# A change to a kernel

A Trainium2 kernel in raw Bass. Each change is traced through the code before it is run; then its result is given, and at the end why.

## The inputs

From the reference program:

~~~python
kernel_name = 'mk_gnn_ffn_d2_gnn_r32_bdd3d2'
~~~

The reference program's inputs, by name, type and shape:

~~~text
x: float32 [256, 512]
src: int32 [8192]
dst: int32 [8192]
L0_gnn_weight: float32 [512, 512]
L0_gnn_bias: float32 [512]
L0_ffn_g_w: float32 [64, 512]
L0_ffn_gate_bias: float32 [64]
L0_ffn_w1: float32 [66, 512, 64]
L0_ffn_w2: float32 [66, 64, 512]
L0_ffn_w3: float32 [66, 512, 64]
L1_gnn_W_l: float32 [512, 512]
L1_gnn_W_r: float32 [512, 512]
L1_gnn_b: float32 [512]
L1_ffn_ln_scale: float32 [512]
L1_ffn_ln_bias: float32 [512]
L1_ffn_shared_in_w: float32 [2048, 512]
L1_ffn_shared_out_w: float32 [512, 1024]
L1_ffn_shared_out_b: float32 [512]
L1_ffn_expert_in_w: float32 [2048, 512]
L1_ffn_expert_out_weight: float32 [8, 512, 1024]
L1_ffn_expert_out_bias: float32 [8, 512]
L1_ffn_group_gate_w: float32 [2, 512]
L1_ffn_expert_gate_w: float32 [8, 512]
L1_ffn_group_bias: float32 [2]
L1_ffn_expert_bias: float32 [8]
~~~

## The kernel

This version passes the check below. Parts that the changes do not touch are left out, as marked.

~~~python
from contextlib import ExitStack
import concourse.bass as bass
from concourse import mybir
F32 = mybir.dt.float32
F32R = mybir.dt.float32r
BF16 = mybir.dt.bfloat16
I32 = mybir.dt.int32
U32 = mybir.dt.uint32
ALU = mybir.AluOpType
ACT = mybir.ActivationFunctionType
AX = mybir.AxisListType
P = 128
TOKENS, FEATURES, EDGES = 256, 512, 8192
TILES = TOKENS // P
CHUNKS = FEATURES // P
EDGE_COLS = EDGES // P
LN_EPS = 1e-5
EXPERTS, TOP_K, PAIRS, ROUTED_PAIRS = 64, 6, 33, 32
UNITS, HIDDEN_CHUNKS, EXPERTS1, GROUPS = 16, 8, 8, 2
GATES1 = EXPERTS1 + GROUPS
SLOTS = 4
SLAB_W = 2048
PAIR_W = 1536
UNIT_W = 1024
GCN_SLAB = 0
PAIR_SLAB = 1
SAGE_R_SLAB = PAIR_SLAB + PAIRS
SAGE_L_SLAB = SAGE_R_SLAB + 1
IN_SLAB = SAGE_L_SLAB + 1
IN_SLABS = UNITS // 2
OUT_SLAB = IN_SLAB + IN_SLABS
OUT_SLABS = 2 + 2 * EXPERTS1
SLABS = OUT_SLAB + OUT_SLABS
HOT_COLS, HOT_BUFS = 4, 4
HOT_GROUPS = EDGE_COLS // HOT_COLS
HOT_ROUNDS = HOT_GROUPS // HOT_BUFS
LOOP_FIRST, LOOP_ROUNDS = 2, 7
LOOP_END = LOOP_FIRST + LOOP_ROUNDS * SLOTS
BIG = 1e30
def slab_width(s):
    return PAIR_W if PAIR_SLAB <= s < SAGE_R_SLAB else SLAB_W
def used_value(s):
    return s + 1 if s < IN_SLAB else s + 1 - IN_SLABS
def build(nc, x_in, src_in, dst_in, gcn_w_in, gcn_b_in, pairs_in, gates_in, gate_bias_in,
          sage_r_in, sage_l_in, sage_b_in, ln_scale_in, ln_bias_in, units_in, outs_in, out_bias_in,
          gate1_bias_in, out):
    with ExitStack() as ctx:
        def sb(name, shape, dt=F32):
            return ctx.enter_context(nc.sbuf_tensor(name, shape, dt))
        def sem(name):
            return ctx.enter_context(nc.semaphore(name))
        raw = [sb(f"raw{i}", [P, SLAB_W]) for i in range(SLOTS)]
# ... lines 53 to 58 left out
        sage_b = sb("sage_b", [P, FEATURES])
        gate_bias = sb("gate_bias", [P, EXPERTS])
        gate1_bias = sb("gate1_bias", [P, GATES1])
        out_bias = sb("out_bias", [EXPERTS1 + 1, FEATURES])
        ident = sb("ident", [P, P])
        diag = sb("diag", [P, TILES, TOKENS])
        iota_i = sb("iota_i", [P, TOKENS], I32)
        iota_b = sb("iota_b", [P, TOKENS, HOT_COLS], BF16)
        iota_f = sb("iota_f", [P, EXPERTS])
        minus_half = sb("minus_half", [P, TILES])
        pair_sel_f = sb("pair_sel_f", [4, P])
# ... lines 70 to 72 left out
        hot_slots = range(2, SLOTS)
        hot = [raw[slot][:].bitcast(BF16).rearrange("p (b e n j) -> p b e n j", e=2, n=TOKENS, j=HOT_COLS)[:, b]
               for slot in hot_slots for b in range(HOT_BUFS // len(hot_slots))]
        count_t = sb("count_t", [P, TILES, TOKENS])
        both_ways = sb("both_ways", [P, TILES, TOKENS])
# ... lines 78 to 93 left out
        stats = sb("stats", [P, TILES, 6])
        mean_var = sb("mean_var", [P, TILES, 2])
        var_eps = sb("var_eps", [P, TILES])
        rstd = sb("rstd", [P, TILES])
        top = sb("top", [P, TILES, 8])
        top_i = sb("top_i", [P, TILES, 8], U32)
        top_f = sb("top_f", [P, TILES, 8])
        neg_max = sb("neg_max", [P, TILES])
        exp_sum = sb("exp_sum", [P, TILES])
        exp_rec = sb("exp_rec", [P, TILES])
        probs = sb("probs", [P, TILES, EXPERTS])
        picked = sb("picked", [P, TILES, EXPERTS])
        replaced = sb("replaced", [P, TILES, EXPERTS])
        not_top = sb("not_top", [P, TILES, EXPERTS])
        comb = sb("comb", [P, TILES, EXPERTS])
        comb_parts = sb("comb_parts", [P, TILES, 2, EXPERTS], F32R)
        combT = sb("combT", [P, TOKENS], F32R)
        logits1 = sb("logits1", [P, TILES, GATES1])
        group_on = sb("group_on", [P, TILES, GROUPS])
        group_pen = sb("group_pen", [P, TILES, GROUPS])
        e1 = sb("e1", [P, TILES, EXPERTS1])
        p1 = sb("p1", [P, TILES, EXPERTS1])
        hits1 = sb("hits1", [P, TILES, 2, EXPERTS1])
        count1 = sb("count1", [P, TILES, P])
        count1T = sb("count1T", [EXPERTS1 + 1, TOKENS])
        comb1 = sb("comb1", [P, TILES, EXPERTS1])
        silu = [sb(f"silu{i}", [P, TOKENS]) for i in range(2)]
        glu = [sb(f"glu{i}", [P, TOKENS]) for i in range(2)]
        g = [sb(f"g{i}", [P, TOKENS]) for i in range(2)]
        g_hi = [sb(f"g_hi{i}", [P, TOKENS], F32R) for i in range(2)]
        g_lo = [sb(f"g_lo{i}", [P, TOKENS], F32R) for i in range(2)]
        hid = sb("hid", [P, 2 * UNITS * TOKENS], F32R)
        hid_hi, hid_lo = hid[:, 0:UNITS * TOKENS], hid[:, UNITS * TOKENS:]
        comb_rows = hid[0:4, 0:ROUTED_PAIRS * TOKENS]
        bank = [ctx.enter_context(nc.psum_tensor(f"bank{i}", [P, 512], F32)) for i in range(8)]
        y = bank[0:2]
        gate_ps = bank[2:4]
        up_ps = bank[4:6]
        misc = bank[6:8]
        pair_banks = [(gate_ps[0], up_ps[0]), (gate_ps[1], up_ps[1]), (y[0], y[1]), (misc[0], misc[1])]
        edges_in, x_in_s, consts_in = sem("edges_in"), sem("x_in"), sem("consts_in")
        raw_in = [sem(f"raw_in{i}") for i in range(SLOTS)]
# ... lines 136 to 151 left out
        comb_ready, comb_hi_done, comb_lo_done = sem("comb_ready"), sem("comb_hi_done"), sem("comb_lo_done")
        combT_ps, combT_ready, rows_in = sem("combT_ps"), sem("combT_ready"), sem("rows_in")
        up_ready, silu_done, glu_done = sem("up_ready"), sem("silu_done"), sem("glu_done")
        spread, g_done, g_hi_done, g_lo_done = sem("spread"), sem("g_done"), sem("g_hi_done"), sem("g_lo_done")
# ... lines 156 to 164 left out
        def tile_of(a, t):
            return a[:, :, t * P:(t + 1) * P]
        def low_wait(eng, s):
            eng.wait_ge(lo_done, s)
        @block.sync
        def _(sp):
            def load(slot, source, width):
                sp.dma_start(raw[slot][:, 0:width], source).then_inc(raw_in[slot], 16)
            sp.dma_start(edges_i[:, 0, :], src_in.rearrange("(p j) -> p j", p=P)).then_inc(edges_in, 16)
            sp.dma_start(edges_i[:, 1, :], dst_in.rearrange("(p j) -> p j", p=P)).then_inc(edges_in, 16)
# ... lines 175 to 217 left out
        def _(pool):
            chain = [0]
            def link(ins):
                chain[0] += 1
                ins.then_inc(pool_chain, 1)
                pool.wait_ge(pool_chain, chain[0])
# ... lines 224 to 230 left out
            def inverse_roots(n):
                for t in range(TILES):
                    pool.wait_ge(var_ready, TILES * (n - 1) + t + 1)
                    nc.gpsimd.tensor_tensor(rstd[:, t:t + 1], var_eps[:, t:t + 1], minus_half[:, t:t + 1],
                                            ALU.pow).then_inc(rstd_ready, 1)
            inverse_roots(1)
            pool.wait_ge(hi_done, GCN_SLAB + 1)
            nc.gpsimd.tensor_tensor(w_lo[0][:], raw[0][:], w_hi[0][:].bitcast(F32), ALU.subtract).then_inc(gcn_lo_done, 1)
            nc.gpsimd.tensor_copy(iota_f[:], iota_i[:, 0:EXPERTS]).then_inc(pool_const, 1)
            link(nc.gpsimd.memset(diag[:], 0.0))
            nc.gpsimd.affine_select(out=diag[:], in_=diag[:], compare_op=ALU.not_equal, fill=1.0, base=0,
# ... lines 242 to 263 left out
        def _(act):
            act.dma_start(gcn_b[:], gcn_b_in.partition_broadcast(P)).then_inc(consts_in, 16)
            act.wait_ge(pad_done, 1)
            act.dma_start(gates[:, :, 0:EXPERTS + GATES1], gates_in).then_inc(consts_in, 16)
            act.dma_start(gate_bias[:], gate_bias_in.partition_broadcast(P)).then_inc(consts_in, 16)
            act.dma_start(sage_b[:], sage_b_in.partition_broadcast(P)).then_inc(consts_in, 16)
            act.dma_start(gate1_bias[:], gate1_bias_in.partition_broadcast(P)).then_inc(consts_in, 16)
            act.dma_start(out_bias[:], out_bias_in).then_inc(consts_in, 16)
            def high(s, slot, width, used=None):
                act.wait_ge(raw_in[slot], (s - slot) * (16 // SLOTS) + 16)
                if used is not None:
                    act.wait_ge(slab_used, used)
                nc.scalar.activation(w_hi[slot][:, 0:width], raw[slot][:, 0:width], ACT.Copy).then_inc(hi_done, 1)
            def split_transposed(n):
                for t in range(TILES):
                    act.wait_ge(transposed, TILES * n + t + 1)
                    nc.scalar.activation(tile_of(zT_hi, t), misc[t][:].rearrange("p (c n) -> p c n", c=CHUNKS),
                                         ACT.Copy).then_inc(zT_hi_done, 1)
            def copy_logits(n):
                act.wait_ge(logitsT_ready, n)
                nc.scalar.activation(logitsT[:], misc[1][:, 0:TOKENS], ACT.Copy).then_inc(logitsT_copied, 1)
            high(0, 0, SLAB_W)
            split_transposed(0)
            act.wait_ge(consts_in, 16 * 6)
            nc.scalar.activation(gates_hi[:], gates[:], ACT.Copy).then_inc(gates_hi_done, 1)
            high(PAIR_SLAB, PAIR_SLAB, PAIR_W)
            for t in range(TILES):
                act.wait_ge(hot_used, HOT_GROUPS)
                nc.scalar.activation(count_t[:, t, :], gate_ps[t][:, 0:TOKENS], ACT.Copy).then_inc(count_copied, 1)
            for t, ready in enumerate((u_ps_ready, slab_used)):
                act.wait_ge(ready, 1)
                act.wait_ge(dinv_ready, 1)
                nc.scalar.activation(u_hi[:, t, :], y[t][:], ACT.Copy, scale=dinv[:, t:t + 1]).then_inc(u_hi_done, 1)
            for s in range(PAIR_SLAB + 1, SLOTS):
                high(s, s, PAIR_W)
            split_transposed(1)
            copy_logits(1)
            def act_silu(k, q, source=None):
                act.wait_ge(up_ready, k + 1)
                nc.scalar.activation(silu[q][:], (source or gate_ps[q])[:, 0:TOKENS], ACT.Silu).then_inc(silu_done, 1)
            def act_g_high(k, q, dest=None):
                act.wait_ge(g_done, k + 1)
                nc.scalar.activation(g_hi[q][:] if dest is None else dest, g[q][:], ACT.Copy).then_inc(g_hi_done, 1)
            for t in range(TILES):
                act.wait_ge(max_ready, 1)
                nc.scalar.activation(probs[:, t, :], misc[0][:, t * P:t * P + EXPERTS], ACT.Exp,
                                     bias=neg_max[:, t:t + 1], accum_out=exp_sum[:, t:t + 1]).then_inc(exp_ready, 1)
            act_silu(0, 0)
            act.wait_ge(comb_ready, TILES)
            nc.scalar.activation(comb_parts[:, :, 0, :], comb[:], ACT.Copy).then_inc(comb_hi_done, 1)
            act_g_high(0, 0)
            act.wait_ge(combT_ps, 1)
            nc.scalar.activation(combT[:], misc[0][:, 0:TOKENS], ACT.Copy).then_inc(combT_ready, 1)
            act.wait_ge(combT_ready, 1)
            for k in range(2):
                for part in range(2):
                    first = part * EXPERTS + k
                    row = 2 * k + part
                    act.dma_start(comb_rows[row:row + 1, :].bitcast(F32).rearrange("r (a n) -> r a n", n=TOKENS),
                                  combT[first:part * EXPERTS + EXPERTS:2, :].bitcast(F32)).then_inc(rows_in, 16)
            high(4, 0, PAIR_W, used=1)
            act_silu(1, 1)
            act_g_high(1, 1)
            high(5, 1, PAIR_W, used=2)
            with act.Fori(0, LOOP_ROUNDS) as i:
                for j in range(SLOTS):
                    p = SLOTS * i + (LOOP_FIRST + j)
                    act_silu(p, j % 2)
                    act_g_high(p, j % 2)
                    high(p + 4, (LOOP_FIRST + j) % SLOTS, PAIR_W, used=p + 1)
            for p in range(LOOP_END, PAIRS):
                act_silu(p, p % 2)
                act_g_high(p, p % 2)
                high(p + 4, (p + 4) % SLOTS, slab_width(p + 4), used=p + 1)
            high(IN_SLAB + 1, (IN_SLAB + 1) % SLOTS, SLAB_W, used=used_value(IN_SLAB - 3))
            split_transposed(2)
            for b in range(2):
                act.wait_ge(agg_ready, b + 1)
                nc.scalar.activation(aggT_hi[:, 2 * b:2 * b + 2, :],
                                     gate_ps[b][:].rearrange("p (c n) -> p c n", c=2), ACT.Copy).then_inc(zT_hi_done, 1)
            for s in (IN_SLAB + 2, IN_SLAB + 3):
                high(s, s % SLOTS, SLAB_W, used=used_value(s - SLOTS))
            split_transposed(3)
            copy_logits(2)
            with act.Fori(0, IN_SLABS // SLOTS) as i:
                for j in range(SLOTS):
                    for v in range(2):
                        unit = (2 * SLOTS) * i + (2 * j + v)
                        act_silu(PAIRS + unit, (PAIRS + v) % 2, pair_banks[(2 * j + v) % 4][0])
                        act_g_high(PAIRS + unit, (PAIRS + v) % 2, hid_hi[:, bass.ds(unit * TOKENS, TOKENS)])
                    high(SLOTS * i + (IN_SLAB + SLOTS + j), (IN_SLAB + j) % SLOTS, SLAB_W)
            act.wait_ge(exp1_in, 1)
            nc.scalar.activation(p1[:], e1[:], ACT.Exp).then_inc(exp1_done, 1)
            high(12 * SLOTS, 0, SLAB_W, used=used_value(11 * SLOTS))
            act.wait_ge(count1T_ps, 1)
            nc.scalar.activation(count1T[:], misc[1][0:EXPERTS1 + 1, 0:TOKENS], ACT.Copy).then_inc(count1T_ready, 1)
            with act.Fori(0, 3) as i:
                for j in range(1, SLOTS + 1):
                    high(SLOTS * i + (12 * SLOTS + j), j % SLOTS, SLAB_W, used=SLOTS * i + used_value(11 * SLOTS + j))
            for s in range(15 * SLOTS + 1, SLABS):
                high(s, s % SLOTS, SLAB_W, used=used_value(s - SLOTS))
        @block.vector
        def _(dve):
            chain = [0]
            def link(ins):
                chain[0] += 1
                ins.then_inc(dve_chain, 1)
                dve.wait_ge(dve_chain, chain[0])
            def count(ins):
                chain[0] += 1
                ins.then_inc(dve_chain, 1)
                return chain[0]
            def done(value):
                dve.wait_ge(dve_chain, value)
            def norm_stats(source, t, factor=1.0, eps=LN_EPS):
                link(nc.vector.bn_stats(stats[:, t, :], source[:, t, :]))
                link(nc.vector.bn_aggr(mean_var[:, t, :], stats[:, t, :]))
                nc.vector.tensor_scalar(var_eps[:, t:t + 1], mean_var[:, t, 1:2], factor, eps, ALU.mult,
                                        ALU.add).then_inc(var_ready, 1)
            def norm_apply(source, t, n):
                dve.wait_ge(rstd_ready, TILES * (n - 1) + t + 1)
                nc.vector.tensor_scalar(z[:, t, :], source[:, t, :], mean_var[:, t, 0:1], rstd[:, t:t + 1],
                                        ALU.subtract, ALU.mult).then_inc(z_ready, 1)
            def add_and_norm(add, n):
                link(add(0))
                norm_stats(resid, 0)
                added_1 = count(add(1))
                norm_apply(resid, 0, n)
                done(added_1)
                norm_stats(resid, 1)
                norm_apply(resid, 1, n)
            def low(s, slot, width):
                dve.wait_ge(hi_done, s + 1)
                nc.vector.tensor_tensor(w_lo[slot][:, 0:width], raw[slot][:, 0:width],
                                        w_hi[slot][:, 0:width].bitcast(F32), ALU.subtract).then_inc(lo_done, 1)
            def low_transposed(n):
                for t in range(TILES):
                    dve.wait_ge(zT_hi_done, TILES * (n if n < 3 else n + 1) + t + 1)
                    nc.vector.tensor_tensor(tile_of(zT_lo, t), misc[t][:].rearrange("p (c n) -> p c n", c=CHUNKS),
                                            tile_of(zT_hi, t).bitcast(F32), ALU.subtract).then_inc(zT_lo_done, 1)
            dve.wait_ge(edges_in, 32)
            link(nc.vector.tensor_copy(edges_b[:], edges_i[:]))
            def hot_group(group, b):
                nc.vector.tensor_tensor(
                    hot[b],
                    edges_b[:, :, bass.ds(group * HOT_COLS, HOT_COLS)].unsqueeze(2).to_broadcast([P, 2, TOKENS, HOT_COLS]),
                    iota_b[:].unsqueeze(1).to_broadcast([P, 2, TOKENS, HOT_COLS]), ALU.is_equal).then_inc(hot_ready, 1)
            dve.wait_ge(pool_const, 1)
# ... lines 412 to 428 left out
            for t in range(TILES):
                dve.wait_ge(count_copied, t + 1)
                dve.wait_ge(count_flipped, t + 1)
                link(nc.vector.tensor_tensor(both_ways[:, t, :], up_ps[t][:, 0:TOKENS], count_t[:, t, :], ALU.add))
                nc.vector.scalar_tensor_tensor(adj[:, t, :], both_ways[:, t, :], 1.0, diag[:, t, :], ALU.min, ALU.add,
                                               accum_out=deg[:, t:t + 1]).then_inc(deg_ready, 1)
            for t in range(TILES):
                link(nc.vector.tensor_reduce(in_deg[:, t:t + 1], up_ps[t][:, 0:TOKENS], axis=AX.X, op=ALU.add))
            link(nc.vector.tensor_scalar(in_deg[:], in_deg[:], 1.0, None, ALU.max))
            link(nc.vector.reciprocal(rdeg[:], in_deg[:]))
            dve.wait_ge(dinv_ready, 1)
            for t in range(TILES):
                dve.wait_ge(u_hi_done, t + 1)
                nc.vector.scalar_tensor_tensor(u_lo[:, t, :], y[t][:], dinv[:, t:t + 1], u_hi[:, t, :].bitcast(F32),
                                               ALU.mult, ALU.subtract).then_inc(u_lo_done, 1)
            dve.wait_ge(bias_added, TILES)
            def add_gcn(t):
                dve.wait_ge(gcn_ready, t + 1)
                return nc.vector.scalar_tensor_tensor(resid[:, t, :], gate_ps[t][:], dinv[:, t:t + 1], resid[:, t, :],
                                                      ALU.mult, ALU.add)
            add_and_norm(add_gcn, 2)
            low_transposed(1)
            for s in range(PAIR_SLAB, PAIR_SLAB + 2):
                low(s, s % SLOTS, PAIR_W)
            dve.wait_ge(logits_ready, 1)
            scores = misc[0][:, 0:TILES * P].rearrange("p (t e) -> p t e", e=P)[:, :, 0:EXPERTS]
            link(nc.vector.tensor_reduce(neg_max[:], scores, axis=AX.X, op=ALU.max))
            nc.vector.tensor_scalar(neg_max[:], neg_max[:], -1.0, None, ALU.mult).then_inc(max_ready, 1)
            dve.wait_ge(exp_ready, TILES)
            link(nc.vector.reciprocal(exp_rec[:], exp_sum[:]))
            step = [count(nc.vector.scalar_tensor_tensor(picked[:, t, :], probs[:, t, :], exp_rec[:, t:t + 1],
                                                         gate_bias[:], ALU.mult, ALU.add)) for t in range(TILES)]
            after = []
            for t in range(TILES):
                done(step[t])
                after.append(count(nc.vector.max(top[:, t, :], picked[:, t, :])))
            step = after
            after = []
            for t in range(TILES):
# ... lines 468 to 487 left out
            after = []
            for t in range(TILES):
                done(step[t])
                after.append(count(nc.vector.scalar_tensor_tensor(
                    replaced[:, t, :], iota_f[:], top_f[:, t, TOP_K + 1:TOP_K + 2], not_top[:, t, :],
                    ALU.is_equal, ALU.add)))
            step = after
            link(nc.vector.tensor_scalar(exp_rec[:], exp_rec[:], -1.0, None, ALU.mult))
            for t in range(TILES):
                done(step[t])
                nc.vector.scalar_tensor_tensor(comb[:, t, :], probs[:, t, :], exp_rec[:, t:t + 1], replaced[:, t, :],
                                               ALU.mult, ALU.mult).then_inc(comb_ready, 1)
            dve.wait_ge(silu_done, 1)
            nc.vector.tensor_tensor(g[0][:], silu[0][:], up_ps[0][:, 0:TOKENS], ALU.mult).then_inc(g_done, 1)
            dve.wait_ge(comb_hi_done, 1)
            nc.vector.tensor_tensor(comb_parts[:, :, 1, :], comb[:], comb_parts[:, :, 0, :].bitcast(F32),
                                    ALU.subtract).then_inc(comb_lo_done, 1)
            dve.wait_ge(g_hi_done, 1)
            nc.vector.tensor_tensor(g_lo[0][:], g[0][:], g_hi[0][:].bitcast(F32), ALU.subtract).then_inc(g_lo_done, 1)
            def gated(k, q, weighted, dest=None, source=None):
                dve.wait_ge(silu_done, k + 1)
                if weighted:
                    nc.vector.tensor_tensor(glu[q][:], silu[q][:], up_ps[q][:, 0:TOKENS], ALU.mult).then_inc(glu_done, 1)
                    dve.wait_ge(spread, k)
                    dve.wait_ge(glu_done, k)
                    nc.vector.tensor_tensor(g[q][:], glu[q][:], misc[q][:, 0:TOKENS], ALU.mult).then_inc(g_done, 1)
                else:
                    nc.vector.tensor_tensor(g[q][:], silu[q][:], source[:, 0:TOKENS], ALU.mult).then_inc(g_done, 1)
                dve.wait_ge(g_hi_done, k + 1)
                hi, lo = (g_hi[q][:], g_lo[q][:]) if dest is None else dest
                nc.vector.tensor_tensor(lo, g[q][:], hi.bitcast(F32), ALU.subtract).then_inc(g_lo_done, 1)
            low(PAIR_SLAB + 2, (PAIR_SLAB + 2) % SLOTS, PAIR_W)
            gated(1, 1, True)
            low(4, 0, PAIR_W)
            with dve.Fori(0, LOOP_ROUNDS) as i:
                for j in range(SLOTS):
                    p = SLOTS * i + (LOOP_FIRST + j)
                    gated(p, j % 2, True)
                    low(p + 3, (LOOP_FIRST + j + 3) % SLOTS, PAIR_W)
            for p in range(LOOP_END, PAIRS):
                gated(p, p % 2, True)
                if p + 3 < SAGE_L_SLAB:
                    low(p + 3, (p + 3) % SLOTS, slab_width(p + 3))
            dve.wait_ge(slab_used, SAGE_R_SLAB)
            add_and_norm(lambda t: nc.vector.tensor_tensor(resid[:, t, :], resid[:, t, :], y[t][:], ALU.add), 3)
            low_transposed(2)
            low(SAGE_L_SLAB, SAGE_L_SLAB % SLOTS, SLAB_W)
            for b in range(2):
                dve.wait_ge(zT_hi_done, 6 + b + 1)
                nc.vector.tensor_tensor(aggT_lo[:, 2 * b:2 * b + 2, :],
                                        gate_ps[b][:].rearrange("p (c n) -> p c n", c=2),
                                        aggT_hi[:, 2 * b:2 * b + 2, :].bitcast(F32), ALU.subtract).then_inc(zT_lo_done, 1)
            low(IN_SLAB, IN_SLAB % SLOTS, SLAB_W)
            dve.wait_ge(bias_added, 2 * TILES)
            for t, (ready, value) in enumerate(((sage_ready, 1), (slab_used, SAGE_R_SLAB + 1))):
                dve.wait_ge(ready, value)
                link(nc.vector.tensor_tensor(x[:, t, :], x[:, t, :], up_ps[t][:], ALU.add))
            dve.wait_ge(affine_in, 32)
            for t, (ready, value) in enumerate(((sage_ready, 2), (slab_used, SAGE_L_SLAB + 1))):
                dve.wait_ge(ready, value)
                link(nc.vector.scalar_tensor_tensor(resid[:, t, :], y[t][:], rdeg[:, t:t + 1], x[:, t, :],
                                                    ALU.mult, ALU.add))
                norm_stats(resid, t, 1.0 + LN_EPS, LN_EPS * LN_EPS)
                nc.vector.scalar_tensor_tensor(z[:, t, :], resid[:, t, :], mean_var[:, t, 0:1], ln_scale,
                                               ALU.subtract, ALU.mult).then_inc(scaled, 1)
                dve.wait_ge(rstd_ready, 3 * TILES + t + 1)
                dve.wait_ge(scaled, t + 1)
                nc.vector.scalar_tensor_tensor(z[:, t, :], z[:, t, :], rstd[:, t:t + 1], ln_bias,
                                               ALU.mult, ALU.add).then_inc(z_ready, 1)
            low_transposed(3)
            for s in (IN_SLAB + 1, IN_SLAB + 2):
                low(s, s % SLOTS, SLAB_W)
            dve.wait_ge(logits_ready, 2)
            nc.vector.tensor_tensor(
                logits1[:], misc[1][:, 0:TILES * P].rearrange("p (t e) -> p t e", e=P)[:, :, EXPERTS:EXPERTS + GATES1],
                gate1_bias[:].unsqueeze(1).to_broadcast([P, TILES, GATES1]), ALU.add).then_inc(logits1_ready, 1)
            with dve.Fori(0, IN_SLABS // SLOTS) as i:
                for j in range(SLOTS):
                    for v in range(2):
                        unit = (2 * SLOTS) * i + (2 * j + v)
                        gated(PAIRS + unit, (PAIRS + v) % 2, False, source=pair_banks[(2 * j + v) % 4][1],
                              dest=(hid_hi[:, bass.ds(unit * TOKENS, TOKENS)], hid_lo[:, bass.ds(unit * TOKENS, TOKENS)]))
                    low(SLOTS * i + (IN_SLAB + SLOTS - 1 + j), (IN_SLAB - 1 + j) % SLOTS, SLAB_W)
            dve.wait_ge(logits1_ready, 1)
            nc.vector.tensor_tensor(group_on[:, :, 0], logits1[:, :, EXPERTS1], logits1[:, :, EXPERTS1 + 1],
                                    ALU.is_ge).then_inc(dve_chain, 1)
            chain[0] += 1
            link(nc.vector.tensor_tensor(group_on[:, :, 1], logits1[:, :, EXPERTS1 + 1], logits1[:, :, EXPERTS1],
                                         ALU.is_gt))
            link(nc.vector.tensor_scalar(group_pen[:], group_on[:], BIG, -BIG, ALU.mult, ALU.add))
            def spread_group(a, t):
                return a[:, t, :].unsqueeze(2).to_broadcast([P, GROUPS, EXPERTS1 // GROUPS])
            def by_group(a, t):
                return a[:, t, 0:EXPERTS1].rearrange("p (g e) -> p g e", g=GROUPS)
            for t in range(TILES):
                link(nc.vector.tensor_tensor(by_group(e1, t), by_group(logits1, t), spread_group(group_on, t), ALU.mult))
                link(nc.vector.tensor_tensor(by_group(e1, t), by_group(e1, t), spread_group(group_pen, t), ALU.add))
            link(nc.vector.tensor_reduce(neg_max[:], e1[:], axis=AX.X, op=ALU.max))
# ... lines 586 to 589 left out
            link(nc.vector.reciprocal(exp_rec[:], exp_sum[:]))
            link(nc.vector.tensor_tensor(p1[:], p1[:], exp_rec[:].unsqueeze(2).to_broadcast([P, TILES, EXPERTS1]), ALU.mult))
            link(nc.vector.tensor_scalar(group_pen[:], group_on[:], -1.0, None, ALU.add))
            for t in range(TILES):
                link(nc.vector.tensor_tensor(by_group(e1, t), by_group(p1, t), spread_group(group_pen, t), ALU.add))
# ... lines 595 to 612 left out
            for t in range(TILES):
                dve.wait_ge(shared_ready, t + 1)
                nc.vector.tensor_tensor(resid[:, t, :], resid[:, t, :], pair_banks[0][t][:], ALU.add).then_inc(added, 1)
            def add_expert(e, q, signal):
                for t in range(TILES):
                    if t == 0:
                        dve.wait_ge(expert_ready, e + 1)
                    else:
                        dve.wait_ge(slab_used, 2 * e + used_value(OUT_SLAB + 3))
                    dve.wait_ge(added, TILES * e + (t + 1))
                    nc.vector.scalar_tensor_tensor(resid[:, t, :], pair_banks[1 - q][t][:],
                                                   comb1[:, t, bass.ds(e, 1)], resid[:, t, :],
                                                   ALU.mult, ALU.add).then_inc(signal, 1)
            with dve.Fori(0, 3) as i:
                for q in range(2):
# ... lines 628 to 634 left out
        def _(pe):
            def product(dest, left, right, start, stop):
                (lh, ll), (rh, rl) = left, right
                nc.tensor.matmul(dest, lh, rh, start=start, stop=False)
                nc.tensor.matmul(dest, lh, rl, start=False, stop=False)
                return nc.tensor.matmul(dest, ll, rh, start=False, stop=stop)
            def parts(a, index):
                return a[0][index], a[1][index]
            def transpose_tokens(n):
                for t in range(TILES):
                    pe.wait_ge(z_ready, TILES * n + t + 1)
                    for c in range(CHUNKS):
                        last = nc.tensor.transpose(misc[t][:, c * P:(c + 1) * P], z[:, t, c * P:(c + 1) * P], ident[:])
                    last.then_inc(transposed, 1)
            activ, agg = (zT_hi, zT_lo), (aggT_hi, aggT_lo)
            def dense(dest, left, s, ready):
                slot = s % SLOTS
                pe.wait_ge(hi_done, s + 1)
                low_wait(pe, s)
                for t, signal in enumerate((ready, slab_used)):
                    dense_tile(dest[t], left, slot, t, signal)
            def dense_tile(dest, left, slot, t, signal):
                for c in range(CHUNKS):
                    last = product(dest[:], parts(left, (slice(None), c, slice(t * P, (t + 1) * P))),
                                   (w_hi[slot][:, c * FEATURES:(c + 1) * FEATURES],
                                    w_lo[slot][:, c * FEATURES:(c + 1) * FEATURES]), c == 0, c == CHUNKS - 1)
                last.then_inc(signal, 1)
            def gate_and_up(slot, offset, banks):
                for k, dest in enumerate(banks):
                    for c in range(CHUNKS):
                        at = offset + (k * CHUNKS + c) * P
                        last = product(dest[:, 0:TOKENS], (w_hi[slot][:, at:at + P], w_lo[slot][:, at:at + P]),
                                       parts(activ, (slice(None), c, slice(None))), c == 0, c == CHUNKS - 1)
                last.then_inc(up_ready, 1)
                return last
            def count_group(group, b, start=False, stop=False):
                pe.wait_ge(hot_ready, group + 1)
                for j in range(HOT_COLS):
                    for t in range(TILES):
                        last = nc.tensor.matmul(gate_ps[t][:, 0:TOKENS], hot[b][:, 0, t * P:(t + 1) * P, j],
                                                hot[b][:, 1, :, j], start=start and j == 0,
                                                stop=stop and j == HOT_COLS - 1)
                last.then_inc(hot_used, 1)
            def count_round(r):
                for b in range(HOT_BUFS):
                    count_group(HOT_BUFS * r + b, b, start=r == 0 and b == 0,
                                stop=r == HOT_ROUNDS - 1 and b == HOT_BUFS - 1)
# ... lines 682 to 711 left out
            def router(n):
                pe.wait_ge(zT_hi_done, TILES * n)
                pe.wait_ge(zT_lo_done, TILES * n)
                for c in range(CHUNKS):
                    last = product(misc[1][:, 0:TOKENS], parts((gates_hi, gates_lo), (slice(None), c, slice(None))),
                                   parts(activ, (slice(None), c, slice(None))), c == 0, c == CHUNKS - 1)
                last.then_inc(logitsT_ready, 1)
            def router_flip(n, dest):
                pe.wait_ge(logitsT_copied, n)
                for t in range(TILES):
                    last = nc.tensor.transpose(dest[:, t * P:(t + 1) * P], logitsT[:, t * P:(t + 1) * P], ident[:])
                last.then_inc(logits_ready, 1)
            router(2)
            def pair_in(p, slot, q):
                s = p + PAIR_SLAB
                pe.wait_ge(hi_done, s + 1)
                low_wait(pe, s)
                return gate_and_up(slot, 0, (gate_ps[q], up_ps[q]))
            def pair_spread(p, q):
                nc.tensor.matmul(misc[q][:, 0:TOKENS], pair_sel[:], comb_rows[:, bass.ds((p - 1) * TOKENS, TOKENS)],
                                 start=True, stop=True).then_inc(spread, 1)
            def pair_out(p, slot, q, start=False, stop=False):
                pe.wait_ge(g_lo_done, p + 1)
                for t in range(TILES):
                    last = product(y[t][:], (g_hi[q][:, t * P:(t + 1) * P], g_lo[q][:, t * P:(t + 1) * P]),
                                   (w_hi[slot][:, 2 * FEATURES:PAIR_W], w_lo[slot][:, 2 * FEATURES:PAIR_W]), start, stop)
                last.then_inc(slab_used, 1)
                return last
            router_flip(1, misc[0])
            pair_in(0, 1, 0)
            pair_in(1, 2, 1)
            pe.wait_ge(comb_hi_done, 1)
            pe.wait_ge(comb_lo_done, 1)
            for t in range(TILES):
                last = nc.tensor.transpose(misc[0][:, t * P:(t + 1) * P],
                                           comb_parts[:, t, :, :].rearrange("p a e -> p (a e)").bitcast(F32), ident[:])
            last.then_inc(combT_ps, 1)
            pair_out(0, 1, 0, start=True)
            pe.wait_ge(rows_in, 64)
            pe.wait_ge(pair_sel_done, 1)
            pair_spread(1, 1)
            pair_in(2, 3, 0)
            pair_spread(2, 0)
            pair_out(1, 2, 1)
            with pe.Fori(0, LOOP_ROUNDS) as i:
                for j in range(SLOTS):
                    p = SLOTS * i + (LOOP_FIRST + j)
                    slot = (LOOP_FIRST + j + PAIR_SLAB) % SLOTS
                    pair_in(p + 1, (slot + 1) % SLOTS, (j + 1) % 2)
                    pair_spread(p + 1, (j + 1) % 2)
                    pair_out(p, slot, j % 2)
            for p in range(LOOP_END, PAIRS):
                if p + 1 < PAIRS:
                    pair_in(p + 1, (p + 2) % SLOTS, (p + 1) % 2)
                    pair_spread(p + 1, (p + 1) % 2)
                pair_out(p, (p + 1) % SLOTS, p % 2, stop=p == PAIRS - 1)
            transpose_tokens(2)
            for b in range(2):
                for c in (2 * b, 2 * b + 1):
                    for s in range(TILES):
                        at = (c % 2) * TOKENS
                        last = nc.tensor.matmul(gate_ps[b][:, at:at + TOKENS], z[:, s, c * P:(c + 1) * P],
                                                count_t[:, s, :], start=s == 0, stop=s == TILES - 1)
                last.then_inc(agg_ready, 1)
            pe.wait_ge(zT_lo_done, 6)
            dense(up_ps, activ, SAGE_R_SLAB, sage_ready)
            pe.wait_ge(zT_lo_done, 8)
            dense(y, agg, SAGE_L_SLAB, sage_ready)
            transpose_tokens(3)
            router(5)
            router_flip(2, misc[1])
            with pe.Fori(0, IN_SLABS // SLOTS) as i:
                for j in range(SLOTS):
# ... lines 785 to 787 left out
                    for v in range(2):
                        k = (2 * SLOTS) * i + (PAIRS + 2 * j + v)
                        pe.wait_ge(g_lo_done, k - 3)
                        if (j, v) == (1, 1):
                            pe.wait_ge(logits1_ready, 1)
                        gate_and_up((IN_SLAB + j) % SLOTS, v * UNIT_W, pair_banks[(2 * j + v) % 4])
            def hidden(unit, t):
                at = unit * TOKENS + t * P
                return hid_hi[:, at:at + P], hid_lo[:, at:at + P]
            def out_half(first_unit, dest, s, slot, half, stop=True, ready=None):
                pe.wait_ge(hi_done, s + half + 1)
                low_wait(pe, s + half)
                for t in range(TILES):
                    for c in range(CHUNKS):
                        last = product(dest[t][:], hidden(first_unit + half * CHUNKS + c, t),
                                       (w_hi[slot + half][:, c * FEATURES:(c + 1) * FEATURES],
                                        w_lo[slot + half][:, c * FEATURES:(c + 1) * FEATURES]),
                                       half == 0 and c == 0, stop and half == 1 and c == CHUNKS - 1)
                    if t == 0 and ready is not None:
                        last.then_inc(ready, 1)
                last.then_inc(slab_used, 1)
            def expert_half(s, slot, q, half):
                out_half(HIDDEN_CHUNKS, pair_banks[1 - q], s, slot, half, ready=expert_ready if half == 1 else None)
            def add_biases(dest):
                pe.wait_ge(count1_ready, 1)
                for n in range(TILES):
                    last = nc.tensor.transpose(misc[1][:, n * P:(n + 1) * P], count1[:, n, :], ident[:])
                last.then_inc(count1T_ps, 1)
                pe.wait_ge(count1T_ready, 1)
                for t in range(TILES):
                    nc.tensor.matmul(dest[t][:], count1T[:, t * P:(t + 1) * P], out_bias[:], start=False,
                                     stop=True).then_inc(shared_ready, 1)
            pe.wait_ge(g_lo_done, PAIRS + UNITS - 3)
            for half in range(2):
                out_half(0, pair_banks[0], OUT_SLAB, 0, half, stop=False)
            pe.wait_ge(g_lo_done, PAIRS + UNITS)
            first = OUT_SLAB + 2
            expert_half(first, first % SLOTS, 0, 0)
# ... lines 826 to 836 left out
_OUT = ((TOKENS, FEATURES), "float32")
def _slabs(**a):
    import numpy as np
    def chunks(w):
        k, n = w.shape
        return w.reshape(k // P, P, n).transpose(1, 0, 2).reshape(P, -1)
    def pair_in(w):
        return w.reshape(PAIRS, 2, CHUNKS, P, 64).transpose(0, 3, 2, 1, 4).reshape(PAIRS, P, -1)
    def units(w):
        return w.reshape(2, HIDDEN_CHUNKS, P, CHUNKS, P).transpose(1, 4, 0, 3, 2).reshape(HIDDEN_CHUNKS, P, -1)
    def outs(w):
        e = w.shape[0]
        return w.transpose(0, 2, 1).reshape(e, 2, CHUNKS, P, FEATURES).transpose(0, 1, 3, 2, 4).reshape(2 * e, P, -1)
# ... lines 850 to 865 left out
def kernel(**inputs):
# ... lines 867 to 871 left out
    for name, a in _slabs(**{k: np.asarray(v) for k, v in inputs.items()}).items():
        a = np.ascontiguousarray(a)
        arrays[f"in_{name}"] = a
        args.append(nc.dram_tensor(f"in_{name}", a.shape, mybir.dt.from_np(a.dtype), kind="ExternalInput").ap())
    args.append(nc.dram_tensor("out", _OUT[0], mybir.dt.from_np(np.dtype(_OUT[1])), kind="ExternalOutput").ap())
# ... lines 877 to 879 left out
~~~

## The check

Each version is built for the chip and then run in the instruction-level simulator with its race detector on. The run must end, and the outputs must be finite and agree with the reference within bounds. A version can fail by a data race, a semaphore race, a deadlock, NaN or inf, wrong values, a read of memory that it has not written, or a refusal by the build. The simulator fills memory that was never written with NaN and refuses most reads of bytes that still belong to an earlier tile.

## Change 1, to the kernel above

~~~diff
--- before.py
+++ after.py
@@ -34,7 +34,7 @@
 HOT_COLS, HOT_BUFS = 4, 4
 HOT_GROUPS = EDGE_COLS // HOT_COLS
 HOT_ROUNDS = HOT_GROUPS // HOT_BUFS
-LOOP_FIRST, LOOP_ROUNDS = 2, 7
+LOOP_FIRST, LOOP_ROUNDS = 3, 7
 LOOP_END = LOOP_FIRST + LOOP_ROUNDS * SLOTS
 BIG = 1e30
 def slab_width(s):
@@ -106,7 +106,8 @@
         replaced = sb("replaced", [P, TILES, EXPERTS])
         not_top = sb("not_top", [P, TILES, EXPERTS])
         comb = sb("comb", [P, TILES, EXPERTS])
-        comb_parts = sb("comb_parts", [P, TILES, 2, EXPERTS], F32R)
+        comb_parts = sb("comb_parts", [P, TILES, 2, 2, ROUTED_PAIRS], F32R)
+        comb_by_place = comb[:].rearrange("p t (a k) -> p t k a", k=2)
         combT = sb("combT", [P, TOKENS], F32R)
         logits1 = sb("logits1", [P, TILES, GATES1])
         group_on = sb("group_on", [P, TILES, GROUPS])
@@ -310,26 +311,25 @@
                                      bias=neg_max[:, t:t + 1], accum_out=exp_sum[:, t:t + 1]).then_inc(exp_ready, 1)
             act_silu(0, 0)
             act.wait_ge(comb_ready, TILES)
-            nc.scalar.activation(comb_parts[:, :, 0, :], comb[:], ACT.Copy).then_inc(comb_hi_done, 1)
+            nc.scalar.activation(comb_parts[:, :, :, 0, :], comb_by_place, ACT.Copy).then_inc(comb_hi_done, 1)
             act_g_high(0, 0)
             act.wait_ge(combT_ps, 1)
             nc.scalar.activation(combT[:], misc[0][:, 0:TOKENS], ACT.Copy).then_inc(combT_ready, 1)
             act.wait_ge(combT_ready, 1)
-            for k in range(2):
-                for part in range(2):
-                    first = part * EXPERTS + k
-                    row = 2 * k + part
-                    act.dma_start(comb_rows[row:row + 1, :].bitcast(F32).rearrange("r (a n) -> r a n", n=TOKENS),
-                                  combT[first:part * EXPERTS + EXPERTS:2, :].bitcast(F32)).then_inc(rows_in, 16)
+            act.dma_start(comb_rows.bitcast(F32).rearrange("r (a n) -> r a n", n=TOKENS),
+                          combT[:].bitcast(F32)).then_inc(rows_in, 16)
+            act_silu(1, 1)
             high(4, 0, PAIR_W, used=1)
-            act_silu(1, 1)
             act_g_high(1, 1)
             high(5, 1, PAIR_W, used=2)
+            act_silu(2, 0)
+            act_g_high(2, 0)
+            high(6, 2, PAIR_W, used=3)
             with act.Fori(0, LOOP_ROUNDS) as i:
                 for j in range(SLOTS):
                     p = SLOTS * i + (LOOP_FIRST + j)
-                    act_silu(p, j % 2)
-                    act_g_high(p, j % 2)
+                    act_silu(p, (LOOP_FIRST + j) % 2)
+                    act_g_high(p, (LOOP_FIRST + j) % 2)
                     high(p + 4, (LOOP_FIRST + j) % SLOTS, PAIR_W, used=p + 1)
             for p in range(LOOP_END, PAIRS):
                 act_silu(p, p % 2)
@@ -441,6 +441,7 @@
                 dve.wait_ge(u_hi_done, t + 1)
                 nc.vector.scalar_tensor_tensor(u_lo[:, t, :], y[t][:], dinv[:, t:t + 1], u_hi[:, t, :].bitcast(F32),
                                                ALU.mult, ALU.subtract).then_inc(u_lo_done, 1)
+            low(PAIR_SLAB, PAIR_SLAB, PAIR_W)
             dve.wait_ge(bias_added, TILES)
             def add_gcn(t):
                 dve.wait_ge(gcn_ready, t + 1)
@@ -448,8 +449,8 @@
                                                       ALU.mult, ALU.add)
             add_and_norm(add_gcn, 2)
             low_transposed(1)
-            for s in range(PAIR_SLAB, PAIR_SLAB + 2):
-                low(s, s % SLOTS, PAIR_W)
+            for s in range(PAIR_SLAB + 1, SLOTS):
+                low(s, s, PAIR_W)
             dve.wait_ge(logits_ready, 1)
             scores = misc[0][:, 0:TILES * P].rearrange("p (t e) -> p t e", e=P)[:, :, 0:EXPERTS]
             link(nc.vector.tensor_reduce(neg_max[:], scores, axis=AX.X, op=ALU.max))
@@ -500,32 +501,36 @@
             dve.wait_ge(silu_done, 1)
             nc.vector.tensor_tensor(g[0][:], silu[0][:], up_ps[0][:, 0:TOKENS], ALU.mult).then_inc(g_done, 1)
             dve.wait_ge(comb_hi_done, 1)
-            nc.vector.tensor_tensor(comb_parts[:, :, 1, :], comb[:], comb_parts[:, :, 0, :].bitcast(F32),
+            nc.vector.tensor_tensor(comb_parts[:, :, :, 1, :], comb_by_place, comb_parts[:, :, :, 0, :].bitcast(F32),
                                     ALU.subtract).then_inc(comb_lo_done, 1)
             dve.wait_ge(g_hi_done, 1)
             nc.vector.tensor_tensor(g_lo[0][:], g[0][:], g_hi[0][:].bitcast(F32), ALU.subtract).then_inc(g_lo_done, 1)
-            def gated(k, q, weighted, dest=None, source=None):
-                dve.wait_ge(silu_done, k + 1)
-                if weighted:
-                    nc.vector.tensor_tensor(glu[q][:], silu[q][:], up_ps[q][:, 0:TOKENS], ALU.mult).then_inc(glu_done, 1)
-                    dve.wait_ge(spread, k)
-                    dve.wait_ge(glu_done, k)
-                    nc.vector.tensor_tensor(g[q][:], glu[q][:], misc[q][:, 0:TOKENS], ALU.mult).then_inc(g_done, 1)
-                else:
-                    nc.vector.tensor_tensor(g[q][:], silu[q][:], source[:, 0:TOKENS], ALU.mult).then_inc(g_done, 1)
+            def multiply(p, q):
+                dve.wait_ge(silu_done, p + 1)
+                nc.vector.tensor_tensor(glu[q][:], silu[q][:], up_ps[q][:, 0:TOKENS], ALU.mult).then_inc(glu_done, 1)
+            def split_g(k, hi, lo, q):
                 dve.wait_ge(g_hi_done, k + 1)
-                hi, lo = (g_hi[q][:], g_lo[q][:]) if dest is None else dest
                 nc.vector.tensor_tensor(lo, g[q][:], hi.bitcast(F32), ALU.subtract).then_inc(g_lo_done, 1)
-            low(PAIR_SLAB + 2, (PAIR_SLAB + 2) % SLOTS, PAIR_W)
-            gated(1, 1, True)
+            def weigh(p, q):
+                dve.wait_ge(spread, p)
+                dve.wait_ge(glu_done, p)
+                nc.vector.tensor_tensor(g[q][:], glu[q][:], misc[q][:, 0:TOKENS], ALU.mult).then_inc(g_done, 1)
+                split_g(p, g_hi[q][:], g_lo[q][:], q)
+            multiply(1, 1)
             low(4, 0, PAIR_W)
+            weigh(1, 1)
+            multiply(2, 0)
+            weigh(2, 0)
+            low(5, 1, PAIR_W)
             with dve.Fori(0, LOOP_ROUNDS) as i:
                 for j in range(SLOTS):
                     p = SLOTS * i + (LOOP_FIRST + j)
-                    gated(p, j % 2, True)
+                    multiply(p, (LOOP_FIRST + j) % 2)
+                    weigh(p, (LOOP_FIRST + j) % 2)
                     low(p + 3, (LOOP_FIRST + j + 3) % SLOTS, PAIR_W)
             for p in range(LOOP_END, PAIRS):
-                gated(p, p % 2, True)
+                multiply(p, p % 2)
+                weigh(p, p % 2)
                 if p + 3 < SAGE_L_SLAB:
                     low(p + 3, (p + 3) % SLOTS, slab_width(p + 3))
             dve.wait_ge(slab_used, SAGE_R_SLAB)
@@ -565,8 +570,12 @@
                 for j in range(SLOTS):
                     for v in range(2):
                         unit = (2 * SLOTS) * i + (2 * j + v)
-                        gated(PAIRS + unit, (PAIRS + v) % 2, False, source=pair_banks[(2 * j + v) % 4][1],
-                              dest=(hid_hi[:, bass.ds(unit * TOKENS, TOKENS)], hid_lo[:, bass.ds(unit * TOKENS, TOKENS)]))
+                        q = (PAIRS + v) % 2
+                        dve.wait_ge(silu_done, unit + (PAIRS + 1))
+                        nc.vector.tensor_tensor(g[q][:], silu[q][:], pair_banks[(2 * j + v) % 4][1][:, 0:TOKENS],
+                                                ALU.mult).then_inc(g_done, 1)
+                        split_g(PAIRS + unit, hid_hi[:, bass.ds(unit * TOKENS, TOKENS)],
+                                hid_lo[:, bass.ds(unit * TOKENS, TOKENS)], q)
                     low(SLOTS * i + (IN_SLAB + SLOTS - 1 + j), (IN_SLAB - 1 + j) % SLOTS, SLAB_W)
             dve.wait_ge(logits1_ready, 1)
             nc.vector.tensor_tensor(group_on[:, :, 0], logits1[:, :, EXPERTS1], logits1[:, :, EXPERTS1 + 1],
@@ -744,22 +753,27 @@
             pe.wait_ge(comb_lo_done, 1)
             for t in range(TILES):
                 last = nc.tensor.transpose(misc[0][:, t * P:(t + 1) * P],
-                                           comb_parts[:, t, :, :].rearrange("p a e -> p (a e)").bitcast(F32), ident[:])
+                                           comb_parts[:, t].rearrange("p k part a -> p (k part a)").bitcast(F32), ident[:])
             last.then_inc(combT_ps, 1)
             pair_out(0, 1, 0, start=True)
-            pe.wait_ge(rows_in, 64)
+            pair_in(2, 3, 0)
+            pe.wait_ge(rows_in, 16)
             pe.wait_ge(pair_sel_done, 1)
             pair_spread(1, 1)
-            pair_in(2, 3, 0)
             pair_spread(2, 0)
+            pe.wait_ge(glu_done, 1)
+            pair_in(3, 0, 1)
             pair_out(1, 2, 1)
+            pair_spread(3, 1)
+            pair_out(2, 3, 0)
             with pe.Fori(0, LOOP_ROUNDS) as i:
                 for j in range(SLOTS):
                     p = SLOTS * i + (LOOP_FIRST + j)
                     slot = (LOOP_FIRST + j + PAIR_SLAB) % SLOTS
-                    pair_in(p + 1, (slot + 1) % SLOTS, (j + 1) % 2)
-                    pair_spread(p + 1, (j + 1) % 2)
-                    pair_out(p, slot, j % 2)
+                    q = (LOOP_FIRST + j) % 2
+                    pair_in(p + 1, (slot + 1) % SLOTS, 1 - q)
+                    pair_spread(p + 1, 1 - q)
+                    pair_out(p, slot, q)
             for p in range(LOOP_END, PAIRS):
                 if p + 1 < PAIRS:
                     pair_in(p + 1, (p + 2) % SLOTS, (p + 1) % 2)
~~~

### Trace

1. The diff, in order:
   - `LOOP_FIRST` goes 2 to 3, so `LOOP_END` goes 30 to 31.
   - `comb_parts` becomes `[P, 2, 2, 2, 32]`, and the view `comb_by_place` is new.
   - ACT: the high part is copied from the new view. Four row DMAs become one (`rows_in` +16). `act_silu(1,1)` precedes `high(4)`. Pair 2 is peeled, and the loop parity is `(LOOP_FIRST + j) % 2`.
   - DVE: `low(1)` moves before `add_and_norm(add_gcn, 2)`, followed later by `low` of 2 and 3. `gated` is split into `multiply`, `weigh` and `split_g`, and pairs 1 and 2 are peeled. The unit loop is written inline.
   - PE: the transpose input is rearranged, `rows_in` is awaited at 16, and `pair_in(2)`, `pair_in(3)`, `pair_spread(3)` and `pair_out(2)` are reordered or peeled. Loop parity changes.

2. Routing layout. The transposed free index is `k*64 + part*32 + a`. Destination row `r = 2*k + part`, block `a`, takes source partition `32*r + a`. The old code filled row `2*k + part` from partitions `part*64 + k + 2a`, the same content. Both DMA sides hold 4*32*256 = 128*256 elements in the same order, and the rearrangement splits the free dim only. `comb_by_place` covers experts 2a+k, giving [P, 2, 2, 32] like `comb_parts[:, :, :, 0, :]`. Partitions come from dim 0 on the compute operands. One DMA adds 16, and the Trainium skill's DMA page says the full 16 means that all its data has landed, so `pe.wait_ge(rows_in, 16)` suits the single remaining DMA.

3. Can the peeled PE prologue overwrite a bank in use? `pair_in(2, 3, 0)` writes `gate_ps[0]` and `up_ps[0]`. The preceding `pair_out(0)` waits `g_lo_done` 1, which follows silu 0 and the `g[0]` product, so both reads are over. `pair_in(3, 0, 1)` writes `gate_ps[1]` and `up_ps[1]`. `pe.wait_ge(glu_done, 1)` follows `multiply(1, 1)`, the reader of `up_ps[1]`, and that waited `silu_done` 2, the end of the reader of `gate_ps[1]`. `pair_spread(2, 0)` overwrites `misc[0]` after `rows_in`, which follows the `combT` copy. `pair_spread(3, 1)` follows `pair_out(1)`, whose `g_lo_done` 2 covers the read of `misc[1]`. All are ordered.

4. Is there a circular wait? `pair_in(3)` needs `hi_done` 5 and `lo_done` 4. ACT does silu 1 (needs `up_ready` 2), then `high(4)` with `slab_used` 1. DVE does `multiply(1)`, then `low(4)`. Neither needs `pair_in(3)`. `weigh(1)` needs `spread` 1, issued before it. ACT then runs g high 1, `high(5)` at `slab_used` 2 (from `pair_out(0)`), and silu 2 at `up_ready` 3 (from `pair_in(2)`). DVE continues through `multiply(2)`, `weigh(2)` and `low(5)`. `pair_out(1)` gives `slab_used` 3, which frees `high(6)`. `pair_in(4)` needs `hi_done` 6 and `lo_done` 5, both available. The prologue advances.

5. Reuse of SBUF by parity. `g_hi[0]` for pair 2 is written after `high(5, used=2)`, so `pair_out(0)` is done. `g_hi[1]` for pair 3 follows `high(6, used=3)`, so `pair_out(1)` is done. The `g_lo` writes wait on the matching `g_hi_done`. `silu[1]` for pair 3 is written after `g_done` 2, past `multiply(1)`. `glu_done` equals p after `multiply(p)`, matching `weigh`. The early `low(1)` waits `hi_done` 2, and ACT produces `high(PAIR_SLAB)` before the `u_hi` copies that DVE has already awaited, so it adds no stall cycle.

6. Counts of slabs. ACT high: 0, 1, 2, 3, 4, 5, 6, then p+4 from 7. DVE low: 1, 2, 3, 4, 5, then p+3 from 6. At p=3 the low slot is (3+3)%4 = 2 and 6%4 = 2. At p=17 (i=3, j=2), high is slab 21 in slot (3+2)%4 = 1, correct. PE at p=3 uses slot (3+1)%4 = 0 for slab 4, correct. The inline unit product waits `silu_done` at `unit + 34`, equal to the former k+1.

7. Do the fixed widths still fit the last trips? The last trip is i=6, j=3: p = 24+6 = 30. DVE runs `low(33, 1, PAIR_W)`, and slab 33 is the last pair slab, so 1536 columns is right. ACT runs `high(p + 4, (LOOP_FIRST + j) % SLOTS, PAIR_W, used=p + 1)`, which is slab 34, slot 2, width 1536. But `SAGE_R_SLAB = 1 + 33 = 34`, and `slab_width(34)` is `SLAB_W` = 2048. Before the change the loop stopped at p=29, slab 33, and the epilogue handled 34 with `slab_width(p + 4)`. Now the epilogue starts at p=31, slab 35, so slab 34 is converted only over columns 0 to 1535.

8. Who else could have written `w_hi[2][:, 1536:2048]`? Slot 2 holds slabs 2, 6, 10, ..., 30, all pair slabs of width 1536. The only earlier full-width high is slab 0, in slot 0. The hot matrices live in `raw[2]` and `raw[3]`, not in `w_hi`. The allocation lines 53 to 58 are left out; no printed line writes these columns before slab 34 is read. They are therefore not written by anything shown before that read, and the simulator fills them with NaN.

9. Who reads them? At p=31 DVE runs `low(34, 2, slab_width(34))`, width 2048: it subtracts `w_hi[2][:, 0:2048]` from `raw[2]`. Its wait, `hi_done` 35, is met by the short copy, so nothing stops it. `w_lo[2][:, 1536:2048]` becomes NaN. Then `dense(up_ps, activ, SAGE_R_SLAB, sage_ready)` uses chunk c=3, columns 1536:2048, of both halves. Products with NaN spread over all of `up_ps`, then `x`, `resid`, and the output.

10. Weighing. The reordered bank uses and waits close. The certain fault on every schedule is the 512 missing columns of slab 34: the DVE subtraction reads bytes never written and gets the fill. The symptom should be NaN at that subtraction or in the output; being reported as an unwritten read is the near alternative. The left-out SP lines do not alter the ACT width. The forecast is a failure by NaN.

Verdict before the run: it produces NaN or inf (chance of passing: 4 in 100).

### Result

The version read memory that it had not written, or went out of bounds.

~~~text
RuntimeError: Attempt to read data for sbuf tensor w_hi2 (id: 12) accessed memory that's partially uninitialized
~~~

## Trying a fix

Step 7 found this fault: at p=30 ACT converts slab 34 with `PAIR_W`, 1536 columns of 2048. The message's `w_hi2` is slot 2, where step 9's `low(34, ...)` reads all 2048. Taking ACT's last round out of its `Fori` lets `slab_width(p + 4)` choose, without disturbing the shared constants.

~~~diff
--- before.py
+++ after.py
@@ -326,5 +326,5 @@
             act_g_high(2, 0)
             high(6, 2, PAIR_W, used=3)
-            with act.Fori(0, LOOP_ROUNDS) as i:
+            with act.Fori(0, LOOP_ROUNDS - 1) as i:
                 for j in range(SLOTS):
                     p = SLOTS * i + (LOOP_FIRST + j)
@@ -332,5 +332,5 @@
                     act_g_high(p, (LOOP_FIRST + j) % 2)
                     high(p + 4, (LOOP_FIRST + j) % SLOTS, PAIR_W, used=p + 1)
-            for p in range(LOOP_END, PAIRS):
+            for p in range(LOOP_END - SLOTS, PAIRS):
                 act_silu(p, p % 2)
                 act_g_high(p, p % 2)
~~~

ACT's loop now covers p=3 to 26 and its tail 27 to 32, so slabs 31 to 36 keep their order, parities, slots and counts, and slab 34 gets 2048 columns. DVE's loop stops at slab 33, and PE's passes no width. The remaining risk is the left-out SP code: a short load of slab 34, or a load order tied to `LOOP_FIRST`, would now show. The run's reaching this read makes a missing load unlikely. Chance of passing: 87 in 100.

The patched version passed the check.

The pass confirms the width fault in the simulator; the patched version was not run on a chip. The patch cures it: ACT's tail takes p = 27 to 32 and converts slab 34 at 2048 columns. Both hunks belong together, so neither was tested alone. Four pairs leave ACT's `Fori` for unrolled code, and the rest of the change stays. The forecast's left-out SP risk did not show.

## Why change 1 failed

The rule comes from the code and the message: for most reads, DVE's subtraction here among them, whatever is later read must first be written over its whole width. Before the change the fixed-width loop ended at p = 29, slab 33, the last pair slab, and the epilogue chose the width of slab 34.

By the code, a chip (not run) could give wrong values too: `dense` multiplies by leftover bytes. The error's size depends on them, because `w_lo` subtracts them and the low-by-low product is dropped.

The trace in hindsight. The cause was found, but the failure kind was missed: NaN was forecast, and the run stopped at an uninitialized read. Step 7 decided it, with step 8 giving the slot's history.

Step 9, "`w_lo[2][:, 1536:2048]` becomes NaN": false for this run; the simulator raised an error on the read, so no NaN was carried on. Its "Products with NaN spread over all of `up_ps`" is false for the same reason, as is step 10's statement that the subtraction "gets the fill". Step 10, "The forecast is a failure by NaN": false likewise; the near alternative it named, an unwritten read, is what happened.

Step 8 rested partly on left-out lines 53 to 58; the message bears it out. The patched version keeps the reordered prologue of steps 3 to 5, which settles those doubts for the simulator only.

To carry over. When a loop with a fixed width gets a new first index or trip count, compute its last index plus the prefetch distance, and check that the item it reaches still has that width. If not, find which later reader uses the full width.
